# Start-up loads and A transposition split across engines, with a rebalanced Scalar/Vector tail for the last expert pair

A Trainium2 kernel in raw Bass, reviewed for correctness before it was run.

## The reference

~~~python
import numpy as np
import jax
import jax.numpy as jnp
def _softmax(x, axis=-1):
    return jax.nn.softmax(x, axis=axis)
def _gelu(x):
    return jax.nn.gelu(x, approximate=True)
def _silu(x):
    return jax.nn.silu(x)
def _sigmoid(x):
    return jax.nn.sigmoid(x)
def _layernorm(x, axis=-1, eps=1e-05):
    m = jnp.mean(x, axis=axis, keepdims=True)
    v = jnp.var(x, axis=axis, keepdims=True)
    return (x - m) / jnp.sqrt(v + eps)
def _scatter_add(tgt, idx, src, axis=0):
    return tgt.at[idx].add(src)
def _segment_sum(src, seg, n):
    return jax.ops.segment_sum(src, seg, n)
kernel_name = 'mk_adaln_ffn_d1_seqx_r4_321f85'
def setup_inputs(seed: int=0):
    np.random.seed(seed)
    _w = jnp.asarray
    def _rec_inputs():
        import jax
        import jax.numpy as jnp
        _rk = jax.random.key(seed)
        x = -0.000125 + 0.9999 * jax.random.normal(jax.random.fold_in(_rk, 1), (8, 256, 1024), jnp.float32)
        _lenS = 256 - jax.random.randint(jax.random.fold_in(_rk, 7), (8,), 0, max(1, 256 // 4) + 1, jnp.int32)
        _lenS2 = 256 - jax.random.randint(jax.random.fold_in(_rk, 8), (8,), 0, max(1, 256 // 4) + 1, jnp.int32)
        itok_B_3_7 = jax.random.randint(jax.random.fold_in(_rk, 11), (8,), 3, 8, jnp.int32)
        return (x, itok_B_3_7)
    x, itok_B_3_7 = _rec_inputs()
    def _L0_cond_setup():
        import jax, jax.numpy as jnp
        import numpy as np
        RANK = 16
        ALPHA = 16.0
        SCALING = ALPHA / RANK
        N_ADAPTERS = 8
        IN_F = 1024
        OUT_F = 1024
        BATCH = 4
        SEQ = 512
        key = jax.random.key(seed)
        kx, ka, kb, ki = jax.random.split(key, 4)
        x = jax.random.normal(kx, (BATCH, SEQ, IN_F), dtype=jnp.float32)
        A = jax.random.normal(ka, (N_ADAPTERS, OUT_F, RANK), dtype=jnp.float32) * 0.02
        B = jax.random.normal(kb, (N_ADAPTERS, RANK, IN_F), dtype=jnp.float32) * 0.02
        adapter_ids = jax.random.randint(ki, (BATCH,), 0, N_ADAPTERS, dtype=jnp.int32)
        return {'x': x, 'A': A, 'B': B, 'adapter_ids': adapter_ids}
    _L0_cond_all = _L0_cond_setup()
    _L0_cond_in = {k: v for k, v in _L0_cond_all.items() if k in ('A', 'B')}
    del _L0_cond_all
    def _L0_ffn_setup():
        import jax, jax.numpy as jnp
        import numpy as np
        TOP_K = 2
        key = jax.random.key(seed)
        k1, k2, k3 = jax.random.split(key, 3)
        B, S, H, O, E = (32, 1, 1024, 1024, 8)
        x = jax.random.normal(k1, (B, S, H), dtype=jnp.float32)
        gate_w = jax.random.normal(k2, (H, E), dtype=jnp.float32) * 0.02
        expert_w = jax.random.normal(k3, (E, H, O), dtype=jnp.float32) * 0.02
        return {'x': x, 'gate_w': gate_w, 'expert_w': expert_w}
    _L0_ffn_all = _L0_ffn_setup()
    _L0_ffn_in = {k: v for k, v in _L0_ffn_all.items() if k in ('gate_w', 'expert_w')}
    del _L0_ffn_all
    return {'x': x, 'itok_B_3_7': itok_B_3_7, 'L0_cond_A': _L0_cond_in['A'], 'L0_cond_B': _L0_cond_in['B'], 'L0_ffn_gate_w': _L0_ffn_in['gate_w'], 'L0_ffn_expert_w': _L0_ffn_in['expert_w']}
def reference(x, itok_B_3_7, L0_cond_A, L0_cond_B, L0_ffn_gate_w, L0_ffn_expert_w):
    import jax
    import jax.numpy as jnp
    def _L0_cond_ref(x, A, B, adapter_ids):
        import jax, jax.numpy as jnp
        import numpy as np
        RANK = 16
        ALPHA = 16.0
        SCALING = ALPHA / RANK
        N_ADAPTERS = 8
        IN_F = 1024
        OUT_F = 1024
        BATCH = 4
        SEQ = 512
        B_sel = B[adapter_ids]
        A_sel = A[adapter_ids]
        Bx = jnp.einsum('bni,bri->bnr', x, B_sel)
        out = jnp.einsum('bnr,bor->bno', Bx, A_sel)
        return out * SCALING
    def _L0_ffn_ref(x, gate_w, expert_w):
        import jax, jax.numpy as jnp
        import numpy as np
        TOP_K = 2
        E = expert_w.shape[0]
        gate_logits = jnp.einsum('bsh,he->bse', x, gate_w)
        top_vals, top_idx = jax.lax.top_k(gate_logits, TOP_K)
        probs = jax.nn.softmax(top_vals, axis=-1)
        onehot = jax.nn.one_hot(top_idx, E, dtype=x.dtype)
        w_e = jnp.einsum('bsk,bske->bse', probs, onehot)
        expert_out = jnp.einsum('bsh,eho->bseo', x, expert_w)
        out = jnp.einsum('bseo,bse->bso', expert_out, w_e)
        return out
    x = x + _L0_ffn_ref(_L0_cond_ref(x, L0_cond_A, L0_cond_B, itok_B_3_7), L0_ffn_gate_w, L0_ffn_expert_w)
    return x
_drawn_inputs = setup_inputs
def setup_inputs(seed=0):
    import zlib
    import numpy as np
    out = dict(_drawn_inputs(seed))
    spreads = {}
    factors = {}
    for name, (base, spread) in spreads.items():
        noise = np.random.default_rng([zlib.crc32(name.encode()), seed]).standard_normal(out[name].shape)
        drawn = base * np.exp(spread * noise) if base else spread * noise
        out[name] = jnp.asarray(drawn.astype(out[name].dtype))
    for name, factor in factors.items():
        out[name] = (out[name] * factor).astype(out[name].dtype)
    return out
~~~

## The kernel before

This version passed the check below.

~~~python
from contextlib import ExitStack
import concourse.bass as bass
from concourse import mybir
P = 128
Q = 32
F32 = mybir.dt.float32
I32 = mybir.dt.int32
U32 = mybir.dt.uint32
ALU = mybir.AluOpType
ACT = mybir.ActivationFunctionType
AX_X = mybir.AxisListType.X
TOP = 2
LANES8 = 8
DMA = 16
ROUTE_OPS = 15
GAP_OP = 5
PICK_STEPS = 5
LAG = 2
WARM_UP = 16
def adaln_ffn(nc, x, ids, A, B, gate_w, W, out):
    NB, S, D = x.shape
    NA, H, R = A.shape
    E, _, O = W.shape
    J = S // P
    C = D // P
    CG = C // 2
    K = H // P
    HALF = K // 2
    N = 512
    BLOCKS = O // N
    PAIRS = E // 2
    STEPS = BLOCKS * E
    RG = R + E
    BANKS = 4
    QUADS = P // Q
    assert RG <= Q and C % QUADS == 0
    assert NA * R == P and E * R == P and 2 * R == Q and NB == E and E == LANES8 and J == 2 and BLOCKS == 2
    x_dram = x.rearrange("b (p j) i -> p b j i", j=J)
    out_dram = out.rearrange("b (p j) o -> p b j o", j=J)
    A_dram = A.rearrange("a (p k) r -> p a (k r)", k=K)
    W_dram = W.rearrange("e (p k) o -> p e k o", k=K)
    gate_dram = gate_w.rearrange("(p k) e -> p (k e)", k=K)
    with ExitStack() as ctx:
        def sb(name, shape, dt=F32):
            return ctx.enter_context(nc.sbuf_tensor(name, shape, dt))
        def bank(name, shape):
            return ctx.enter_context(nc.psum_tensor(name, shape, F32))
        def sem(name):
            return ctx.enter_context(nc.semaphore(name))
        ids_sb = sb("ids_sb", [P, NB], I32)
        ids_f = sb("ids_f", [P, NB])
        odd_i = sb("odd_i", [P, NB], I32)
        odd_f = sb("odd_f", [P, NB])
        ident = sb("ident", [P, P])
        row_no = sb("row_no", [P, 1])
        count_up = sb("count_up", [P, R])
        other = sb("other", [P, E])
        row_of = sb("row_of", [P, NB])
        pick = sb("pick", [P, NB * R + NB * E])
        picked = sb("picked", [P, NB])
        slot_expert = sb("slot_expert", [P, NB, E])
        A_sb = sb("A_sb", [P, NA, K * R])
        A_T = [sb(f"A_T{v}", [P, K, P]) for v in range(2)]
        B_sb = sb("B_sb", [P, D])
        gate_sb = sb("gate_sb", [P, K * E])
        BG = sb("BG", [P, NB, C, Q])
        BG_now = [sb(f"BG_now{q}", [P, C, Q]) for q in range(2)]
        fold = sb("fold", [P, RG])
        W_sb = [sb(f"W_sb{n}", [P, HALF, N]) for n in range(4)]
        M_sb = sb("M_sb", [P, BLOCKS * NA, N])
        x_in = [sb(f"x_in{q}", [P, J, D]) for q in range(2)]
        x_keep = sb("x_keep", [P, NB, J, D])
        xT = sb("xT", [P, C, J * P])
        BxT = sb("BxT", [P, J * P])
        Bx = [sb(f"Bx{q}", [P, J, RG]) for q in range(2)]
        top = sb("top", [P, J, LANES8])
        top_no = sb("top_no", [P, J, LANES8], U32)
        top_nof = sb("top_nof", [P, J, TOP])
        gap = sb("gap", [P, J])
        exp_gap = sb("exp_gap", [P, J])
        total = sb("total", [P, J])
        prob = sb("prob", [P, J, TOP])
        hot = sb("hot", [P, J, TOP, E])
        w_e = sb("w_e", [P, J, E])
        G = [sb(f"G{q}", [P, J, E, R]) for q in range(2)]
        GT = sb("GT", [P, NB, J * P])
        GT_now = [sb(f"GT_now{q}", [P, J, P]) for q in range(2)]
        ps_P = bank("ps_P", [P, BANKS, N])
        ps_X = [bank(f"ps_X{g}", [P, N]) for g in range(2)]
        ps_B = [bank(f"ps_B{q}", [P, N]) for q in range(2)]
        BX_AT = J * P
        ps_F = [ps_X, ps_B]
        BG_banks = (ps_P[:, 2, :], ps_P[:, 3, :], ps_B[1], ps_B[0])
        A_landed = sem("A_landed")
        B_landed = sem("B_landed")
        ids_landed = sem("ids_landed")
        gate_landed = sem("gate_landed")
        x_landed = [sem(f"x_landed{q}") for q in range(2)]
        W_landed = [sem(f"W_landed{n}") for n in range(4)]
        zeroed = sem("zeroed")
        fold_made = sem("fold_made")
        consts_made = sem("consts_made")
        A_turned = sem("A_turned")
        picks = sem("picks")
        AG_done = sem("AG_done")
        BG_done = sem("BG_done")
        BG_copied = sem("BG_copied")
        xT_done = sem("xT_done")
        xT_copied = [sem(f"xT_copied{g}") for g in range(2)]
        BG_staged = sem("BG_staged")
        BxT_done = sem("BxT_done")
        BxT_copied = sem("BxT_copied")
        x_kept = sem("x_kept")
        Bx_done = sem("Bx_done")
        routed = sem("routed")
        exp_done = sem("exp_done")
        GT_done = sem("GT_done")
        GT_copied = sem("GT_copied")
        GT_staged = sem("GT_staged")
        W_used = sem("W_used")
        slots_freed = sem("slots_freed")
        odd_rows = sem("odd_rows")
        even_rows = sem("even_rows")
        last_wholes = sem("last_wholes")
        F_done = sem("F_done")
        F_added = sem("F_added")
        stored = [sem(f"stored{blk}") for blk in range(2)]
        block = ctx.enter_context(nc.Block())
        def whole(copy, pair, j, odd_adapter):
            blk, i = pair // PAIRS, pair % PAIRS
            n = (2 * pair + (0 if odd_adapter else 1)) % BANKS
            return copy(M_sb[Q * i:Q * i + Q, blk * NA + 2 * j + odd_adapter, :], ps_P[Q * j:Q * j + Q, n, :])
        def first_half(copy, pair, j, odd_adapter):
            blk, i = pair // PAIRS, pair % PAIRS
            n = (2 * pair + (1 if odd_adapter else 0)) % BANKS
            return copy(M_sb[Q * i:Q * i + R, blk * NA + 2 * j + odd_adapter, :], ps_P[Q * j:Q * j + R, n, :])
        def store(engine, b, blk):
            columns = slice(blk * N, (blk + 1) * N)
            engine.dma_start(out_dram[:, bass.ds(b, 1), :, columns].rearrange("p b j n -> p (b j) n"),
                             x_keep[:, bass.ds(b, 1), :, columns].rearrange("p b j n -> p (b j) n")
                             ).then_inc(stored[blk], DMA)
        @block.sync
        def _(sp):
            def place(trip, q):
                step = trip * 2 + q
                return step & (E - 1), ((step >> (E.bit_length() - 1)) & (BLOCKS - 1)) * N
            def load_W(e, column, q, half):
                n = 2 * q + half
                sp.dma_start(W_sb[n][:],
                             W_dram[:, bass.ds(e, 1), half * HALF:(half + 1) * HALF, bass.ds(column, N)]
                             .rearrange("p e k o -> p (e k) o")).then_inc(W_landed[n], DMA)
            def load_x(b, q):
                sp.dma_start(x_in[q][:], x_dram[:, bass.ds(b, 1)].rearrange("p b j i -> p (b j) i")
                             ).then_inc(x_landed[q], DMA)
            def load_ahead(trip, with_x):
                for q in range(2):
                    e, column = (sp.snap(v) for v in place(trip, q))
                    for half in range(2):
                        sp.wait_ge(W_used, trip * 4 + (2 * q + half - 3))
                        sp.sem_inc(slots_freed, 1)
                        load_W(e, column, q, half)
                    if with_x:
                        b = trip * 2 + q
                        sp.wait_ge(x_kept, b - 1)
                        sp.sem_inc(slots_freed, 1)
                        sp.wait_ge(xT_done, b * (2 * J) - 2 * J)
                        sp.sem_inc(slots_freed, 1)
                        load_x(b, q)
            sp.dma_start(A_sb[:], A_dram).then_inc(A_landed, DMA)
            load_W(0, 0, 0, 0)
            sp.dma_start(gate_sb[:], gate_dram).then_inc(gate_landed, DMA)
            sp.dma_start(B_sb[:], B.rearrange("a r i -> (a r) i")).then_inc(B_landed, DMA)
            load_W(0, 0, 0, 1)
            load_x(0, 0)
            load_W(1, 0, 1, 0)
            load_W(1, 0, 1, 1)
            load_x(1, 1)
            with sp.Fori(1, PAIRS) as trip:
                load_ahead(trip, True)
            with sp.Fori(PAIRS, STEPS // 2) as trip:
                load_ahead(trip, False)
            for blk, first in ((0, NB - LAG - 2), (1, NB)):
                with sp.Fori(first, NB * (blk + 1)) as u:
                    sp.wait_ge(F_added, u * J + J)
                    sp.sem_inc(slots_freed, 1)
                    store(sp, u - blk * NB, blk)
            sp.wait_ge(stored[0], NB * DMA)
            sp.wait_ge(stored[1], NB * DMA)
        @block.gpsimd
        def _(pool):
            nc.gpsimd.memset(ident[:], 0.0).then_inc(zeroed, 1)
            nc.gpsimd.memset(fold[:], 0.0).then_inc(zeroed, 1)
            pool.wait_ge(zeroed, 2)
            nc.gpsimd.affine_select(out=ident[:], in_=ident[:], compare_op=ALU.not_equal, fill=1.0, base=0,
                                    pattern=[[-1, P]], channel_multiplier=1).then_inc(consts_made, 1)
            nc.gpsimd.iota(row_no[:], pattern=[[0, 1]], base=0, channel_multiplier=1,
                           allow_small_or_imprecise_dtypes=True).then_inc(consts_made, 1)
            nc.gpsimd.iota(count_up[:], pattern=[[1, R]], base=0, channel_multiplier=0,
                           allow_small_or_imprecise_dtypes=True).then_inc(consts_made, 1)
            for half, value in enumerate((1.0, -1.0)):
                nc.gpsimd.memset(other[:].rearrange("p (i h) -> p i h", h=2)[:, :, half], value).then_inc(consts_made, 1)
            nc.gpsimd.memset(BG[:, :, :, RG:], 0.0).then_inc(zeroed, 1)
            for n in range(QUADS):
                nc.gpsimd.affine_select(out=fold[:], in_=fold[:], compare_op=ALU.not_equal, fill=1.0, base=-n * Q,
                                        pattern=[[-1, RG]], channel_multiplier=1).then_inc(fold_made, 1)
                pool.wait_ge(fold_made, n + 1)
            pool.wait_ge(zeroed, 3)
            def stage_BG(b, q):
                nc.gpsimd.tensor_copy(BG_now[q][:].rearrange("p c n -> p (c n)"),
                                      BG[:, bass.ds(b, 1), :, :].rearrange("p b c n -> p (b c n)")).then_inc(BG_staged, 1)
            def keep_x(trip, q):
                pool.wait_ge(x_landed[q], trip * DMA + DMA)
                nc.gpsimd.tensor_copy(x_keep[:, bass.ds(trip * 2 + q, 1), :, :].rearrange("p b j i -> p (b j) i"),
                                      x_in[q][:]).then_inc(x_kept, 1)
            pool.wait_ge(BG_copied, 2 * len(BG_banks))
            for q in range(2):
                stage_BG(q, q)
                keep_x(0, q)
            with pool.Fori(1, NB // 2) as trip:
                for q in range(2):
                    pool.wait_ge(BxT_done, trip * 2 + (q - 1))
                    stage_BG(trip * 2 + q, q)
                    keep_x(trip, q)
        @block.scalar
        def _(act):
            act.dma_start(ids_sb[:], ids.rearrange("(a b) -> a b", a=1).to_broadcast([P, NB])).then_inc(ids_landed, DMA)
            def copy_BG():
                for n, ps in enumerate(BG_banks):
                    act.wait_ge(BG_done, n + 1)
                    v = ps[:, 0:2 * (P + NB * E)].rearrange("p (c n) -> p c n", c=2)
                    nc.scalar.copy(BG[:, :, 2 * n:2 * n + 2, 0:R],
                                   v[:, :, 0:P].rearrange("p c (b r) -> p b c r", b=NB)).then_inc(BG_copied, 1)
                    nc.scalar.copy(BG[:, :, 2 * n:2 * n + 2, R:RG],
                                   v[:, :, P:].rearrange("p c (b e) -> p b c e", b=NB)).then_inc(BG_copied, 1)
            def copy_xT(b, j):
                act.wait_ge(xT_done, (b * J + j) * 2 + 1)
                nc.scalar.copy(xT[:, 0:CG, j * P:(j + 1) * P],
                               ps_X[0][:].rearrange("p (c t) -> p c t", c=CG)).then_inc(xT_copied[0], 1)
            def odd_adapters(pair, part):
                if part is whole:
                    act.wait_ge(W_used, 4 * pair + 4)
                else:
                    act.wait_ge(odd_rows, 2 * pair + 1)
                    act.wait_ge(even_rows, 2 * pair + 1)
                for j in range(PAIRS):
                    last = part(nc.scalar.copy, pair, j, 1)
                last.then_inc(odd_rows, 1)
            def odd_adapters_after(step):
                if step >= 1:
                    odd_adapters((step - 1) // 2, whole if step % 2 else first_half)
            def copy_GT(b):
                act.wait_ge(GT_done, b + 1)
                nc.scalar.copy(GT[:, b, :], ps_B[b % 2][:, 0:J * P]).then_inc(GT_copied, 1)
            def exps(b):
                act.wait_ge(routed, b * ROUTE_OPS + GAP_OP)
                nc.scalar.activation(exp_gap[:], gap[:], ACT.Exp).then_inc(exp_done, 1)
            def copy_BxT(b):
                act.wait_ge(BxT_done, b + 1)
                nc.scalar.copy(BxT[:], ps_B[b % 2][:, 0:J * P]).then_inc(BxT_copied, 1)
            def stage_GT(u):
                if u >= 2:
                    act.wait_ge(F_done, (u - 1) * J)
                nc.scalar.copy(GT_now[u % 2][:].rearrange("p j t -> p (j t)"), GT[:, u % NB, :]).then_inc(GT_staged, 1)
            copy_BG()
            for b in range(NB):
                if b:
                    copy_BxT(b - 1)
                copy_xT(b, 0)
                if b:
                    exps(b - 1)
                odd_adapters_after(b)
                copy_xT(b, 1)
                if b:
                    copy_GT(b - 1)
            copy_BxT(NB - 1)
            exps(NB - 1)
            odd_adapters_after(E)
            copy_GT(NB - 1)
            act.wait_ge(GT_copied, NB)
            for step in range(E + 1, STEPS - 1):
                odd_adapters_after(step)
                u = step - E - LAG
                if u + 1 >= 0:
                    stage_GT(u + 1)
                if u - 1 >= 0:
                    act.wait_ge(F_added, u * J)
                    store(act, u - 1, 0)
            pair = STEPS // 2 - 1
            act.wait_ge(W_used, 4 * pair + 2)
            for j in range(PAIRS):
                last = whole(nc.scalar.copy, pair, j, 1)
            last.then_inc(odd_rows, 1)
            act.wait_ge(odd_rows, 2 * pair + 1)
            stage_GT(NB - LAG)
            for j in range(PAIRS):
                act.wait_ge(last_wholes, j + 1)
                last = first_half(nc.scalar.copy, pair, j, 1)
            stage_GT(NB - LAG + 1)
            for j in range(PAIRS // 2, PAIRS):
                last = first_half(nc.scalar.copy, pair, j, 0)
            last.then_inc(odd_rows, 1)
            for u in range(NB, 2 * NB):
                stage_GT(u)
        @block.vector
        def _(dve):
            done = [0]
            def pick_step(ins):
                done[0] += 1
                ins.then_inc(picks, 1)
                dve.wait_ge(picks, done[0])
            dve.wait_ge(A_landed, DMA)
            turned = A_sb[:].rearrange("p (j h) (k r) -> p k j h r", h=2, k=K)
            nc.vector.tensor_copy(A_T[0][:].rearrange("p k (a r) -> p k a r", a=NA),
                                  A_sb[:].rearrange("p a (k r) -> p k a r", k=K)).then_inc(A_turned, 1)
            for h in range(2):
                nc.vector.tensor_copy(A_T[1][:].rearrange("p k (j h r) -> p k j h r", h=2, r=R)[:, :, :, h, :],
                                      turned[:, :, :, 1 - h, :]).then_inc(A_turned, 1)
            dve.wait_ge(consts_made, 5)
            dve.wait_ge(ids_landed, DMA)
            pick_step(nc.vector.tensor_copy(ids_f[:], ids_sb[:]))
            pick_step(nc.vector.tensor_scalar(row_of[:], ids_f[:], float(-R), row_no[:, 0:1], ALU.mult, ALU.add))
            pick_r = pick[:, 0:NB * R].rearrange("p (b r) -> p b r", b=NB)
            pick_step(nc.vector.tensor_tensor(pick_r, row_of[:].unsqueeze(2).to_broadcast([P, NB, R]),
                                              count_up[:].unsqueeze(1).to_broadcast([P, NB, R]), ALU.is_equal))
            pick_step(nc.vector.tensor_reduce(picked[:], pick_r, AX_X, ALU.add))
            dve.wait_ge(AG_done, 1)
            pick_step(nc.vector.tensor_tensor(pick[:, NB * R:].rearrange("p (b e) -> p b e", b=NB),
                                              ps_B[0][:, 0:E].unsqueeze(1).to_broadcast([P, NB, E]),
                                              picked[:].unsqueeze(2).to_broadcast([P, NB, E]), ALU.mult))
            assert done[0] == PICK_STEPS
            pick_step(nc.vector.tensor_scalar(odd_i[:], ids_sb[:], 1, None, ALU.bitwise_and))
            pick_step(nc.vector.tensor_copy(odd_f[:], odd_i[:]))
            pick_step(nc.vector.tensor_tensor(slot_expert[:], odd_f[:].unsqueeze(2).to_broadcast([P, NB, E]),
                                              other[:].unsqueeze(1).to_broadcast([P, NB, E]), ALU.mult))
            pick_step(nc.vector.tensor_tensor(slot_expert[:], slot_expert[:],
                                              count_up[:, 0:E].unsqueeze(1).to_broadcast([P, NB, E]), ALU.add))
            def copy_xT(b, j):
                dve.wait_ge(xT_done, (b * J + j) * 2 + 2)
                nc.vector.tensor_copy(xT[:, CG:, j * P:(j + 1) * P],
                                      ps_X[1][:].rearrange("p (c t) -> p c t", c=CG)).then_inc(xT_copied[1], 1)
            def route(b):
                q = b % 2
                n = [0]
                def step(ins):
                    n[0] += 1
                    ins.then_inc(routed, 1)
                def steps_done():
                    dve.wait_ge(routed, b * ROUTE_OPS + n[0])
                dve.wait_ge(Bx_done, b + 1)
                step(nc.vector.tensor_copy(Bx[q][:],
                                           ps_B[q][:, BX_AT:BX_AT + J * RG].rearrange("p (j n) -> p j n", j=J)))
                steps_done()
                step(nc.vector.memset(total[:], 1.0))
                for j in range(J):
                    step(nc.vector.max(top[:, j, :], Bx[q][:, j, R:RG]))
                steps_done()
                step(nc.vector.tensor_tensor(gap[:], top[:, :, 1], top[:, :, 0], ALU.subtract))
                for j in range(J):
                    step(nc.vector.max_index(top_no[:, j, :], top[:, j, :], Bx[q][:, j, R:RG]))
                steps_done()
                step(nc.vector.tensor_copy(top_nof[:], top_no[:, :, 0:TOP]))
                steps_done()
                hot_jk = hot[:].rearrange("p j k e -> p (j k) e")
                step(nc.vector.tensor_tensor(hot_jk,
                                             slot_expert[:, b, :].unsqueeze(1).to_broadcast([P, J * TOP, E]),
                                             top_nof[:].rearrange("p j k -> p (j k)").unsqueeze(2)
                                             .to_broadcast([P, J * TOP, E]), ALU.is_equal))
                dve.wait_ge(exp_done, b + 1)
                step(nc.vector.tensor_tensor(total[:], total[:], exp_gap[:], ALU.add))
                steps_done()
                step(nc.vector.reciprocal(prob[:, :, 0], total[:]))
                steps_done()
                step(nc.vector.tensor_tensor(prob[:, :, 1], prob[:, :, 0], exp_gap[:], ALU.mult))
                steps_done()
                step(nc.vector.tensor_tensor(hot_jk, hot_jk, prob[:].rearrange("p j k -> p (j k)").unsqueeze(2)
                                             .to_broadcast([P, J * TOP, E]), ALU.mult))
                steps_done()
                step(nc.vector.tensor_tensor(w_e[:], hot[:, :, 0, :], hot[:, :, 1, :], ALU.add))
                steps_done()
                for j in range(J):
                    last = nc.vector.tensor_tensor(G[q][:, j, :, :],
                                                   Bx[q][:, j, 0:R].unsqueeze(1).to_broadcast([P, E, R]),
                                                   w_e[:, j, :].unsqueeze(2).to_broadcast([P, E, R]), ALU.mult)
                step(last)
                assert n[0] == ROUTE_OPS
            def even_adapters(pair, part):
                if part is whole:
                    dve.wait_ge(W_used, 4 * pair + 4)
                else:
                    dve.wait_ge(even_rows, 2 * pair + 1)
                    dve.wait_ge(odd_rows, 2 * pair + 1)
                for j in range(PAIRS):
                    last = part(nc.vector.tensor_copy, pair, j, 0)
                last.then_inc(even_rows, 1)
            def even_adapters_after(step):
                if step >= 1:
                    even_adapters((step - 1) // 2, whole if step % 2 else first_half)
            def add(u, q, blk):
                b = u - blk * NB
                for j in range(J):
                    dve.wait_ge(F_done, u * J + (j + 1))
                    v = x_keep[:, bass.ds(b, 1), j, blk * N:(blk + 1) * N].rearrange("p b n -> p (b n)")
                    nc.vector.tensor_tensor(v, v, ps_F[q][j][:], ALU.add).then_inc(F_added, 1)
            for b in range(NB):
                copy_xT(b, 0)
                if b:
                    route(b - 1)
                even_adapters_after(b)
                copy_xT(b, 1)
            route(NB - 1)
            even_adapters_after(E)
            dve.wait_ge(x_kept, NB)
            for step in range(E + 1, STEPS - 1):
                even_adapters_after(step)
                if step - E >= LAG:
                    add(step - E - LAG, step % 2, 0)
            last_pair = STEPS // 2 - 1
            dve.wait_ge(W_used, 2 * STEPS)
            for j in range(PAIRS):
                whole(nc.vector.tensor_copy, last_pair, j, 0).then_inc(last_wholes, 1)
            dve.wait_ge(last_wholes, PAIRS)
            add(NB - LAG - 1, (NB - LAG - 1) % 2, 0)
            dve.wait_ge(odd_rows, 2 * last_pair + 1)
            for j in range(PAIRS // 2):
                last = first_half(nc.vector.tensor_copy, last_pair, j, 0)
            last.then_inc(even_rows, 1)
            for u in range(NB - LAG, NB):
                add(u, u % 2, 0)
            with dve.Fori(PAIRS, 2 * PAIRS) as trip:
                for q in range(2):
                    add(trip * 2 + q, q, 1)
        @block.tensor
        def _(pe):
            def experts_product(trip, q, half, waits):
                step = trip * 2 + q
                n = 2 * q + half
                out_bank = ps_P[:, bass.ds((trip & 1) * 2 + q, 1), :].rearrange("p b n -> p (b n)")
                if waits and (q, half) == (0, 0):
                    pe.wait_ge(odd_rows, trip * 2 - 2)
                    pe.wait_ge(even_rows, trip * 2 - 2)
                pe.wait_ge(W_landed[n], trip * DMA + DMA)
                for k in range(HALF):
                    kk = half * HALF + k
                    last = nc.tensor.matmul(out_bank, A_T[q][:, kk, :], W_sb[n][:, k, :],
                                            start=(kk == 0), stop=(kk == K - 1))
                last.then_inc(W_used, 1)
            def x_transposes(trip, q, j):
                b = trip * 2 + q
                if j == 0:
                    pe.wait_ge(x_landed[q], trip * DMA + DMA)
                for g in range(2):
                    if not (isinstance(b, int) and b == 0 and j == 0):
                        pe.wait_ge(xT_copied[g], b * J + j)
                    for c in range(CG):
                        cc = g * CG + c
                        last = nc.tensor.transpose(ps_X[g][:, c * P:(c + 1) * P],
                                                   x_in[q][:, j, cc * P:(cc + 1) * P], ident[:])
                    last.then_inc(xT_done, 1)
            def BxT_product(trip, q):
                b = trip * 2 + q
                pe.wait_ge(BG_staged, b + 1)
                for g in range(2):
                    pe.wait_ge(xT_copied[g], b * J + J)
                if not (isinstance(trip, int) and trip == 0):
                    pe.wait_ge(GT_copied, b - 1)
                for c in range(C):
                    n = c % QUADS
                    last = nc.tensor.matmul(ps_B[q][n * Q:(n + 1) * Q, 0:J * P], BG_now[q][:, c, :], xT[:, c, :],
                                            start=(c < QUADS), stop=(c >= C - QUADS), tile_position=(0, n * Q))
                last.then_inc(BxT_done, 1)
            def Bx_product(b, q):
                pe.wait_ge(BxT_copied, b + 1)
                for j in range(J):
                    last = nc.tensor.matmul(ps_B[q][:, BX_AT + j * RG:BX_AT + (j + 1) * RG],
                                            BxT[:, j * P:(j + 1) * P], fold[:], start=True, stop=True)
                last.then_inc(Bx_done, 1)
            def g_transposes(b, q):
                pe.wait_ge(routed, b * ROUTE_OPS + ROUTE_OPS)
                for j in range(J):
                    last = nc.tensor.transpose(ps_B[q][:, j * P:(j + 1) * P],
                                               G[q][:, j, :, :].rearrange("p e r -> p (e r)"), ident[:])
                last.then_inc(GT_done, 1)
            def x_step(trip, q, first):
                experts = (trip, 1) if q == 0 else (trip + 1, 0)
                x_transposes(trip, q, 0)
                if not first:
                    Bx_product(trip * 2 + (q - 1), 1 - q)
                experts_product(*experts, 0, not (isinstance(trip, int) and trip == 0))
                x_transposes(trip, q, 1)
                experts_product(*experts, 1, False)
                if not first:
                    g_transposes(trip * 2 + (q - 1), 1 - q)
                BxT_product(trip, q)
            def final(trip, q, blk, waits):
                u = trip * 2 + q
                a = pe.value_load(ids_sb[0:1, bass.ds(u - blk * NB, 1)], min_val=0, max_val=NA - 1)
                pe.wait_ge(GT_staged, u + 1)
                for j in range(J):
                    if waits:
                        pe.wait_ge(F_added, u * J + (j + 1 - 2 * J))
                    nc.tensor.matmul(ps_F[q][j][:], GT_now[q][:, j, :],
                                     M_sb[:, bass.ds(a + blk * NA, 1), :].rearrange("p b n -> p (b n)"),
                                     start=True, stop=True).then_inc(F_done, 1)
            pe.wait_ge(consts_made, 5)
            for _ in range(WARM_UP):
                nc.tensor.matmul(ps_X[0][:, 0:P], ident[:], ident[:], start=True, stop=True)
            pe.wait_ge(A_turned, 1)
            experts_product(0, 0, 0, False)
            pe.wait_ge(gate_landed, DMA)
            for k in range(K):
                last = nc.tensor.matmul(ps_B[0][:, 0:E], A_T[0][:, k, :], gate_sb[:, k * E:(k + 1) * E],
                                        start=(k == 0), stop=(k == K - 1))
            last.then_inc(AG_done, 1)
            experts_product(0, 0, 1, False)
            pe.wait_ge(B_landed, DMA)
            pe.wait_ge(picks, PICK_STEPS)
            for n, ps in enumerate(BG_banks):
                for c in range(2):
                    at = c * (P + NB * E)
                    last = nc.tensor.matmul(ps[:, at:at + P + NB * E], B_sb[:, (2 * n + c) * P:(2 * n + c + 1) * P],
                                            pick[:], start=True, stop=True)
                last.then_inc(BG_done, 1)
            pe.wait_ge(A_turned, 3)
            pe.wait_ge(fold_made, QUADS)
            for q in range(2):
                x_step(0, q, q == 0)
            with pe.Fori(1, PAIRS) as trip:
                for q in range(2):
                    x_step(trip, q, False)
            Bx_product(NB - 1, 1)
            for half in range(2):
                experts_product(PAIRS, 1, half, True)
            g_transposes(NB - 1, 1)
            def block1_trip(trip, final_waits):
                for q in range(2):
                    for half in range(2):
                        experts_product(trip, q, half, True)
                    final(trip - (PAIRS + LAG // 2), q, 0, final_waits)
            pe.wait_ge(ids_landed, DMA)
            block1_trip(PAIRS + 1, False)
            with pe.Fori(PAIRS + 2, 2 * PAIRS) as trip:
                block1_trip(trip, True)
            for q in range(2):
                final(PAIRS - 1, q, 0, True)
            pe.wait_ge(odd_rows, STEPS)
            pe.wait_ge(even_rows, STEPS - 1)
            with pe.Fori(PAIRS, 2 * PAIRS) as trip:
                for q in range(2):
                    final(trip, q, 1, True)
def kernel(x, itok_B_3_7, L0_cond_A, L0_cond_B, L0_ffn_gate_w, L0_ffn_expert_w):
    import numpy as np
    import concourse.bacc as bacc
    from concourse.bass_utils import run_bass_kernel_spmd
    nc = bacc.Bacc("TRN2", target_bir_lowering=False, num_devices=1)
    given = {"x": x, "ids": itok_B_3_7, "A": L0_cond_A, "B": L0_cond_B, "gate_w": L0_ffn_gate_w,
             "W": L0_ffn_expert_w}
    arrays, args = {}, []
    for name, a in given.items():
        a = np.ascontiguousarray(a)
        arrays[f"{name}_dram"] = a
        args.append(nc.dram_tensor(f"{name}_dram", a.shape, mybir.dt.from_np(a.dtype), kind="ExternalInput").ap())
    result = nc.dram_tensor("out_dram", arrays["x_dram"].shape, F32, kind="ExternalOutput").ap()
    adaln_ffn(nc, *args, result)
    r = run_bass_kernel_spmd(nc, [arrays], core_ids=[0])
    return r.results[0]["out_dram"]
~~~

## The change

The change shortens the start and the tail of the kernel. The rearranged copies of A are made half by VectorE and half by ScalarE, the first W load is cut in two so that the first matmuls can begin earlier, and the gate product moves ahead of the expert products. At the end of the x phase the last Bx product and G transposes are interleaved with expert products. The last pair's row copies are shared so that ScalarE and VectorE finish the second block of M sooner.

~~~diff
--- before.py
+++ after.py
@@ -15,9 +15,10 @@
 ROUTE_OPS = 15
 GAP_OP = 5
 PICK_STEPS = 5
 LAG = 2
-WARM_UP = 16
+BEGIN = 2
+WARM_UP = 8
 def adaln_ffn(nc, x, ids, A, B, gate_w, W, out):
     NB, S, D = x.shape
     NA, H, R = A.shape
     E, _, O = W.shape
@@ -96,12 +97,13 @@
         ids_landed = sem("ids_landed")
         gate_landed = sem("gate_landed")
         x_landed = [sem(f"x_landed{q}") for q in range(2)]
         W_landed = [sem(f"W_landed{n}") for n in range(4)]
+        W_begun = sem("W_begun")
         zeroed = sem("zeroed")
         fold_made = sem("fold_made")
         consts_made = sem("consts_made")
-        A_turned = sem("A_turned")
+        A_turned = [sem(f"A_turned{half}") for half in range(2)]
         picks = sem("picks")
         AG_done = sem("AG_done")
         BG_done = sem("BG_done")
         BG_copied = sem("BG_copied")
@@ -138,8 +140,16 @@
             columns = slice(blk * N, (blk + 1) * N)
             engine.dma_start(out_dram[:, bass.ds(b, 1), :, columns].rearrange("p b j n -> p (b j) n"),
                              x_keep[:, bass.ds(b, 1), :, columns].rearrange("p b j n -> p (b j) n")
                              ).then_inc(stored[blk], DMA)
+        def turn_A(copy, half):
+            chunks = slice(half * HALF, (half + 1) * HALF)
+            copy(A_T[0][:, chunks, :].rearrange("p k (a r) -> p k a r", a=NA),
+                 A_sb[:].rearrange("p a (k r) -> p k a r", k=K)[:, chunks]).then_inc(A_turned[half], 1)
+            swapped = A_T[1][:].rearrange("p k (j h r) -> p k j h r", h=2, r=R)
+            given = A_sb[:].rearrange("p (j h) (k r) -> p k j h r", h=2, k=K)
+            for h in range(2):
+                copy(swapped[:, chunks, :, h, :], given[:, chunks, :, 1 - h, :]).then_inc(A_turned[half], 1)
         @block.sync
         def _(sp):
             def place(trip, q):
                 step = trip * 2 + q
@@ -166,12 +176,12 @@
                         sp.wait_ge(xT_done, b * (2 * J) - 2 * J)
                         sp.sem_inc(slots_freed, 1)
                         load_x(b, q)
             sp.dma_start(A_sb[:], A_dram).then_inc(A_landed, DMA)
-            load_W(0, 0, 0, 0)
-            sp.dma_start(gate_sb[:], gate_dram).then_inc(gate_landed, DMA)
+            sp.dma_start(W_sb[0][:, 0:BEGIN, :], W_dram[:, 0, 0:BEGIN, 0:N]).then_inc(W_begun, DMA)
+            sp.dma_start(W_sb[0][:, BEGIN:, :], W_dram[:, 0, BEGIN:HALF, 0:N]).then_inc(W_landed[0], DMA)
+            load_W(0, 0, 0, 1)
             sp.dma_start(B_sb[:], B.rearrange("a r i -> (a r) i")).then_inc(B_landed, DMA)
-            load_W(0, 0, 0, 1)
             load_x(0, 0)
             load_W(1, 0, 1, 0)
             load_W(1, 0, 1, 1)
             load_x(1, 1)
@@ -222,8 +232,9 @@
                     stage_BG(trip * 2 + q, q)
                     keep_x(trip, q)
         @block.scalar
         def _(act):
+            act.dma_start(gate_sb[:], gate_dram).then_inc(gate_landed, DMA)
             act.dma_start(ids_sb[:], ids.rearrange("(a b) -> a b", a=1).to_broadcast([P, NB])).then_inc(ids_landed, DMA)
             def copy_BG():
                 for n, ps in enumerate(BG_banks):
                     act.wait_ge(BG_done, n + 1)
@@ -260,8 +271,10 @@
             def stage_GT(u):
                 if u >= 2:
                     act.wait_ge(F_done, (u - 1) * J)
                 nc.scalar.copy(GT_now[u % 2][:].rearrange("p j t -> p (j t)"), GT[:, u % NB, :]).then_inc(GT_staged, 1)
+            act.wait_ge(A_landed, DMA)
+            turn_A(nc.scalar.copy, 1)
             copy_BG()
             for b in range(NB):
                 if b:
                     copy_BxT(b - 1)
@@ -274,12 +287,13 @@
                     copy_GT(b - 1)
             copy_BxT(NB - 1)
             exps(NB - 1)
             odd_adapters_after(E)
-            copy_GT(NB - 1)
-            act.wait_ge(GT_copied, NB)
             for step in range(E + 1, STEPS - 1):
                 odd_adapters_after(step)
+                if step == E + 1:
+                    copy_GT(NB - 1)
+                    act.wait_ge(GT_copied, NB)
                 u = step - E - LAG
                 if u + 1 >= 0:
                     stage_GT(u + 1)
                 if u - 1 >= 0:
@@ -289,15 +303,17 @@
             act.wait_ge(W_used, 4 * pair + 2)
             for j in range(PAIRS):
                 last = whole(nc.scalar.copy, pair, j, 1)
             last.then_inc(odd_rows, 1)
+            act.wait_ge(W_used, 4 * pair + 4)
+            for j in range(1, PAIRS):
+                whole(nc.scalar.copy, pair, j, 0).then_inc(last_wholes, 1)
             act.wait_ge(odd_rows, 2 * pair + 1)
-            stage_GT(NB - LAG)
-            for j in range(PAIRS):
-                act.wait_ge(last_wholes, j + 1)
+            for j in range(1, PAIRS):
                 last = first_half(nc.scalar.copy, pair, j, 1)
             stage_GT(NB - LAG + 1)
-            for j in range(PAIRS // 2, PAIRS):
+            act.wait_ge(last_wholes, PAIRS - 1)
+            for j in range(2, PAIRS):
                 last = first_half(nc.scalar.copy, pair, j, 0)
             last.then_inc(odd_rows, 1)
             for u in range(NB, 2 * NB):
                 stage_GT(u)
@@ -308,14 +324,9 @@
                 done[0] += 1
                 ins.then_inc(picks, 1)
                 dve.wait_ge(picks, done[0])
             dve.wait_ge(A_landed, DMA)
-            turned = A_sb[:].rearrange("p (j h) (k r) -> p k j h r", h=2, k=K)
-            nc.vector.tensor_copy(A_T[0][:].rearrange("p k (a r) -> p k a r", a=NA),
-                                  A_sb[:].rearrange("p a (k r) -> p k a r", k=K)).then_inc(A_turned, 1)
-            for h in range(2):
-                nc.vector.tensor_copy(A_T[1][:].rearrange("p k (j h r) -> p k j h r", h=2, r=R)[:, :, :, h, :],
-                                      turned[:, :, :, 1 - h, :]).then_inc(A_turned, 1)
+            turn_A(nc.vector.tensor_copy, 0)
             dve.wait_ge(consts_made, 5)
             dve.wait_ge(ids_landed, DMA)
             pick_step(nc.vector.tensor_copy(ids_f[:], ids_sb[:]))
             pick_step(nc.vector.tensor_scalar(row_of[:], ids_f[:], float(-R), row_no[:, 0:1], ALU.mult, ALU.add))
@@ -415,16 +426,16 @@
                 if step - E >= LAG:
                     add(step - E - LAG, step % 2, 0)
             last_pair = STEPS // 2 - 1
             dve.wait_ge(W_used, 2 * STEPS)
-            for j in range(PAIRS):
-                whole(nc.vector.tensor_copy, last_pair, j, 0).then_inc(last_wholes, 1)
+            whole(nc.vector.tensor_copy, last_pair, 0, 0).then_inc(last_wholes, 1)
+            dve.wait_ge(odd_rows, 2 * last_pair + 1)
+            first_half(nc.vector.tensor_copy, last_pair, 0, 1)
             dve.wait_ge(last_wholes, PAIRS)
-            add(NB - LAG - 1, (NB - LAG - 1) % 2, 0)
-            dve.wait_ge(odd_rows, 2 * last_pair + 1)
-            for j in range(PAIRS // 2):
+            for j in range(2):
                 last = first_half(nc.vector.tensor_copy, last_pair, j, 0)
             last.then_inc(even_rows, 1)
+            add(NB - LAG - 1, (NB - LAG - 1) % 2, 0)
             for u in range(NB - LAG, NB):
                 add(u, u % 2, 0)
             with dve.Fori(PAIRS, 2 * PAIRS) as trip:
                 for q in range(2):
@@ -437,10 +448,14 @@
                 out_bank = ps_P[:, bass.ds((trip & 1) * 2 + q, 1), :].rearrange("p b n -> p (b n)")
                 if waits and (q, half) == (0, 0):
                     pe.wait_ge(odd_rows, trip * 2 - 2)
                     pe.wait_ge(even_rows, trip * 2 - 2)
-                pe.wait_ge(W_landed[n], trip * DMA + DMA)
+                first = isinstance(step, int) and step == 0 and half == 0
+                if not first:
+                    pe.wait_ge(W_landed[n], trip * DMA + DMA)
                 for k in range(HALF):
+                    if first and k == BEGIN:
+                        pe.wait_ge(W_landed[n], DMA)
                     kk = half * HALF + k
                     last = nc.tensor.matmul(out_bank, A_T[q][:, kk, :], W_sb[n][:, k, :],
                                             start=(kk == 0), stop=(kk == K - 1))
                 last.then_inc(W_used, 1)
@@ -503,39 +518,43 @@
                                      start=True, stop=True).then_inc(F_done, 1)
             pe.wait_ge(consts_made, 5)
             for _ in range(WARM_UP):
                 nc.tensor.matmul(ps_X[0][:, 0:P], ident[:], ident[:], start=True, stop=True)
-            pe.wait_ge(A_turned, 1)
-            experts_product(0, 0, 0, False)
             pe.wait_ge(gate_landed, DMA)
             for k in range(K):
+                if k % HALF == 0:
+                    pe.wait_ge(A_turned[k // HALF], 1)
                 last = nc.tensor.matmul(ps_B[0][:, 0:E], A_T[0][:, k, :], gate_sb[:, k * E:(k + 1) * E],
                                         start=(k == 0), stop=(k == K - 1))
             last.then_inc(AG_done, 1)
-            experts_product(0, 0, 1, False)
+            pe.wait_ge(W_begun, DMA)
+            for half in range(2):
+                experts_product(0, 0, half, False)
             pe.wait_ge(B_landed, DMA)
             pe.wait_ge(picks, PICK_STEPS)
             for n, ps in enumerate(BG_banks):
                 for c in range(2):
                     at = c * (P + NB * E)
                     last = nc.tensor.matmul(ps[:, at:at + P + NB * E], B_sb[:, (2 * n + c) * P:(2 * n + c + 1) * P],
                                             pick[:], start=True, stop=True)
                 last.then_inc(BG_done, 1)
-            pe.wait_ge(A_turned, 3)
+            for half in range(2):
+                pe.wait_ge(A_turned[half], 3)
             pe.wait_ge(fold_made, QUADS)
             for q in range(2):
                 x_step(0, q, q == 0)
             with pe.Fori(1, PAIRS) as trip:
                 for q in range(2):
                     x_step(trip, q, False)
+            experts_product(PAIRS, 1, 0, True)
             Bx_product(NB - 1, 1)
-            for half in range(2):
-                experts_product(PAIRS, 1, half, True)
-            g_transposes(NB - 1, 1)
+            experts_product(PAIRS, 1, 1, True)
             def block1_trip(trip, final_waits):
                 for q in range(2):
-                    for half in range(2):
-                        experts_product(trip, q, half, True)
+                    experts_product(trip, q, 0, True)
+                    if not final_waits and q == 0:
+                        g_transposes(NB - 1, 1)
+                    experts_product(trip, q, 1, True)
                     final(trip - (PAIRS + LAG // 2), q, 0, final_waits)
             pe.wait_ge(ids_landed, DMA)
             block1_trip(PAIRS + 1, False)
             with pe.Fori(PAIRS + 2, 2 * PAIRS) as trip:
~~~

## The check

The check is the build for the chip, then a run in the instruction-level simulator with its race detector on. The run must end, and the outputs must be finite and agree with the reference within bounds. The ways it can end:

A. it passes
B. a data race: two accesses to the same memory (SBUF, PSUM or DRAM) that nothing orders, a PSUM bank conflict among them
C. a semaphore race: a wait that different increments can meet, or an increment or clear that is not ordered with a wait and can change what the wait sees
D. deadlock or hang: instructions wait on each other for ever, whether the build finds the cycle, the simulator stops, or the run times out
E. NaN or inf turns up in an output or on the way
F. wrong values: finite, but they differ from the reference by more than the check allows
G. a read of memory that was never written or still holds another tile's data, or an access out of bounds
H. the build refuses the kernel: no space, an operand or instruction that the hardware rules do not allow, or a check of the builder such as low-precision accumulation
I. the chip stops the program with an error

## The review, before the run

**Start-up, checked.**
- `turn_A` writes disjoint k halves of `A_T`. VectorE increments `A_turned[0]` and ScalarE `A_turned[1]`, three times each.
- The gate product waits for 1 on each half, which covers `A_T[0]`. Both reach 3 before step 1 uses `A_T[1]`. Both copying engines wait on `A_landed`. The sliced views agree: [128,4,8,16] and [128,4,4,16].
- `W_sb[0]`: chunks 0–1 are covered by `W_begun`, chunks 2–3 by `W_landed[0]` at `k == BEGIN`. `W_landed[0]` still gains 16 per trip. The next load of that slot waits for `W_used` ≥ 1, after both waits.
- `ps_B[0]`: gate product, `AG_done`, pick, `picks` ≥ 5, then the B products. This is ordered.

**Middle, checked.**
- Step 9 now surrounds `Bx_product(7)`. ScalarE's `copy_BxT(7)` precedes its wait for `W_used` ≥ 20, so there is no cycle.
- `g_transposes(7)` follows the first half of step 10. That step needs both row counters at 8, and neither increment needs anything that ScalarE does after its wait on `GT_done`.
- `copy_GT(7)` and the wait `GT_copied` ≥ 8 still precede `stage_GT(0)`. `final` u=1, which overwrites `ps_B`, needs `GT_staged` ≥ 2.

**Tail copies, pair 7.**
- Bank 3, quadrant 0 is read by VectorE alone, and quadrants 1–3 by ScalarE alone.
- Bank 2 is read by ScalarE's wholes up to `odd_rows` = 15. After that VectorE takes quadrants 0–1 and ScalarE 2–3. The Trainium skill's PSUM page treats different quadrants of one bank as safe together, and the old tail relied on that too.
- VectorE's `first_half(..., 0, 1)` waits for `odd_rows` = 15. Its even halves wait for all four `last_wholes`.
- The final counts are `odd_rows` 16 and `even_rows` 15, as PE expects.

**Doubtful: `act.wait_ge(last_wholes, PAIRS - 1)`.** ScalarE adds three increments and VectorE one, with no order between them. The value 3 can therefore mean VectorE's copy plus ScalarE's j=1 and j=2, with j=3 still unfinished. ScalarE then overwrites rows of the j=3 slot. A strict semaphore check could object here, before the end of the run. In practice three more copies and `stage_GT(7)` lie between, so the count should already be 4.

**Least trusted: the count of `GT_staged`.** `stage_GT` is the only incrementer, once per call.
- The ScalarE loop runs steps 9 to 14 with `u = step - E - LAG`, so `stage_GT(u + 1)` stages 0 to 5. That is six.
- The old tail called `stage_GT(NB - LAG)` and `stage_GT(NB - LAG + 1)`, which are 6 and 7. The new tail keeps only `stage_GT(NB - LAG + 1)`.
- `for u in range(NB, 2 * NB)` stages eight more.
- The total was 16. It is now 15.

PE runs `final` for u = 0 to 15, each with `pe.wait_ge(GT_staged, u + 1)`.
- At u=6 the wait for 7 is met by `stage_GT(7)`, which fills `GT_now[1]`. The matmul reads `GT_now[0]`, which still holds batch 4, so batch 6 of block 0 would be wrong.
- At u=7 the wait for 8 is met by `stage_GT(8)`, which only needs `F_done` ≥ 14. From there each wait is met by the following stage, so progress continues and buffer reuse stays ordered.
- `stage_GT(15)` needs `F_done` ≥ 28 and raises `GT_staged` to 15, which admits u=14.
- At u=15 PE needs 16, and ScalarE has no stage left. `F_done` stops at 30. VectorE waits for 31 in `add`, and SP waits for `F_added` ≥ 32 before its last store.

The kernel therefore cannot end. The wrong batch is never compared, because the run stops first. Layouts and shapes are otherwise unchanged, and no read of unwritten memory was found.

Chances: A 2%, B 5%, C 27%, D 60%, E 1%, F 3%, G 1%, H 1%, I 0%.

Forecast: D

## The result

The version failed with a semaphore race.

~~~text
SemaphoreRace: Activation (I-577) waits for semaphore $137 last_wholes >= 3, which can be met by DVE (I-969) (incremented it to 1), Activation (I-567) (incremented it to 2), Activation (I-568) (incremented it to 3) and also by Activation (I-567) (incremented it to 2), Activation (I-568) (incremented it to 3), Activation (I-569) (incremented it to 4): on hardware the wait may pass after either.
~~~

## The repair

A later version passed the same check. Against the failing version:

~~~diff
--- before.py
+++ after.py
@@ -40,7 +40,7 @@
     out_dram = out.rearrange("b (p j) o -> p b j o", j=J)
     A_dram = A.rearrange("a (p k) r -> p a (k r)", k=K)
     W_dram = W.rearrange("e (p k) o -> p e k o", k=K)
-    gate_dram = gate_w.rearrange("(p k) e -> p (k e)", k=K)
+    gate_dram = gate_w.rearrange("(p k) e -> p k e", k=K)
     with ExitStack() as ctx:
         def sb(name, shape, dt=F32):
             return ctx.enter_context(nc.sbuf_tensor(name, shape, dt))
@@ -63,7 +63,9 @@
         A_sb = sb("A_sb", [P, NA, K * R])
         A_T = [sb(f"A_T{v}", [P, K, P]) for v in range(2)]
         B_sb = sb("B_sb", [P, D])
-        gate_sb = sb("gate_sb", [P, K * E])
+        gate_sb = sb("gate_sb", [P, K, E])
+        gate_wide = sb("gate_wide", [P, K, Q])
+        AG_T = sb("AG_T", [P, P])
         BG = sb("BG", [P, NB, C, Q])
         BG_now = [sb(f"BG_now{q}", [P, C, Q]) for q in range(2)]
         fold = sb("fold", [P, RG])
@@ -104,6 +106,9 @@
         consts_made = sem("consts_made")
         A_turned = [sem(f"A_turned{half}") for half in range(2)]
         picks = sem("picks")
+        gate_widened = sem("gate_widened")
+        AG_T_done = sem("AG_T_done")
+        AG_T_copied = sem("AG_T_copied")
         AG_done = sem("AG_done")
         BG_done = sem("BG_done")
         BG_copied = sem("BG_copied")
@@ -141,14 +146,16 @@
             engine.dma_start(out_dram[:, bass.ds(b, 1), :, columns].rearrange("p b j n -> p (b j) n"),
                              x_keep[:, bass.ds(b, 1), :, columns].rearrange("p b j n -> p (b j) n")
                              ).then_inc(stored[blk], DMA)
-        def turn_A(copy, half):
+        def turn_A(copy, half, version):
             chunks = slice(half * HALF, (half + 1) * HALF)
-            copy(A_T[0][:, chunks, :].rearrange("p k (a r) -> p k a r", a=NA),
-                 A_sb[:].rearrange("p a (k r) -> p k a r", k=K)[:, chunks]).then_inc(A_turned[half], 1)
-            swapped = A_T[1][:].rearrange("p k (j h r) -> p k j h r", h=2, r=R)
-            given = A_sb[:].rearrange("p (j h) (k r) -> p k j h r", h=2, k=K)
-            for h in range(2):
-                copy(swapped[:, chunks, :, h, :], given[:, chunks, :, 1 - h, :]).then_inc(A_turned[half], 1)
+            if version == 0:
+                copy(A_T[0][:, chunks, :].rearrange("p k (a r) -> p k a r", a=NA),
+                     A_sb[:].rearrange("p a (k r) -> p k a r", k=K)[:, chunks]).then_inc(A_turned[half], 1)
+            else:
+                swapped = A_T[1][:].rearrange("p k (j h r) -> p k j h r", h=2, r=R)
+                given = A_sb[:].rearrange("p (j h) (k r) -> p k j h r", h=2, k=K)
+                for h in range(2):
+                    copy(swapped[:, chunks, :, h, :], given[:, chunks, :, 1 - h, :]).then_inc(A_turned[half], 1)
         @block.sync
         def _(sp):
             def place(trip, q):
@@ -200,7 +207,8 @@
         def _(pool):
             nc.gpsimd.memset(ident[:], 0.0).then_inc(zeroed, 1)
             nc.gpsimd.memset(fold[:], 0.0).then_inc(zeroed, 1)
-            pool.wait_ge(zeroed, 2)
+            nc.gpsimd.memset(gate_wide[:], 0.0).then_inc(zeroed, 1)
+            pool.wait_ge(zeroed, 3)
             nc.gpsimd.affine_select(out=ident[:], in_=ident[:], compare_op=ALU.not_equal, fill=1.0, base=0,
                                     pattern=[[-1, P]], channel_multiplier=1).then_inc(consts_made, 1)
             nc.gpsimd.iota(row_no[:], pattern=[[0, 1]], base=0, channel_multiplier=1,
@@ -214,7 +222,7 @@
                 nc.gpsimd.affine_select(out=fold[:], in_=fold[:], compare_op=ALU.not_equal, fill=1.0, base=-n * Q,
                                         pattern=[[-1, RG]], channel_multiplier=1).then_inc(fold_made, 1)
                 pool.wait_ge(fold_made, n + 1)
-            pool.wait_ge(zeroed, 3)
+            pool.wait_ge(zeroed, 4)
             def stage_BG(b, q):
                 nc.gpsimd.tensor_copy(BG_now[q][:].rearrange("p c n -> p (c n)"),
                                       BG[:, bass.ds(b, 1), :, :].rearrange("p b c n -> p (b c n)")).then_inc(BG_staged, 1)
@@ -273,7 +281,13 @@
                     act.wait_ge(F_done, (u - 1) * J)
                 nc.scalar.copy(GT_now[u % 2][:].rearrange("p j t -> p (j t)"), GT[:, u % NB, :]).then_inc(GT_staged, 1)
             act.wait_ge(A_landed, DMA)
-            turn_A(nc.scalar.copy, 1)
+            turn_A(nc.scalar.copy, 1, 0)
+            act.wait_ge(gate_landed, DMA)
+            act.wait_ge(zeroed, 3)
+            nc.scalar.copy(gate_wide[:, :, 0:E], gate_sb[:]).then_inc(gate_widened, 1)
+            turn_A(nc.scalar.copy, 1, 1)
+            act.wait_ge(AG_T_done, 1)
+            nc.scalar.copy(AG_T[:], ps_B[1][:, 0:P]).then_inc(AG_T_copied, 1)
             copy_BG()
             for b in range(NB):
                 if b:
@@ -286,8 +300,8 @@
                 if b:
                     copy_GT(b - 1)
             copy_BxT(NB - 1)
+            odd_adapters_after(E)
             exps(NB - 1)
-            odd_adapters_after(E)
             for step in range(E + 1, STEPS - 1):
                 odd_adapters_after(step)
                 if step == E + 1:
@@ -304,12 +318,13 @@
             for j in range(PAIRS):
                 last = whole(nc.scalar.copy, pair, j, 1)
             last.then_inc(odd_rows, 1)
+            stage_GT(NB - LAG)
             act.wait_ge(W_used, 4 * pair + 4)
             for j in range(1, PAIRS):
                 whole(nc.scalar.copy, pair, j, 0).then_inc(last_wholes, 1)
             act.wait_ge(odd_rows, 2 * pair + 1)
             for j in range(1, PAIRS):
-                last = first_half(nc.scalar.copy, pair, j, 1)
+                first_half(nc.scalar.copy, pair, j, 1)
             stage_GT(NB - LAG + 1)
             act.wait_ge(last_wholes, PAIRS - 1)
             for j in range(2, PAIRS):
@@ -325,7 +340,8 @@
                 ins.then_inc(picks, 1)
                 dve.wait_ge(picks, done[0])
             dve.wait_ge(A_landed, DMA)
-            turn_A(nc.vector.tensor_copy, 0)
+            for version in range(2):
+                turn_A(nc.vector.tensor_copy, 0, version)
             dve.wait_ge(consts_made, 5)
             dve.wait_ge(ids_landed, DMA)
             pick_step(nc.vector.tensor_copy(ids_f[:], ids_sb[:]))
@@ -418,8 +434,8 @@
                     route(b - 1)
                 even_adapters_after(b)
                 copy_xT(b, 1)
+            even_adapters_after(E)
             route(NB - 1)
-            even_adapters_after(E)
             dve.wait_ge(x_kept, NB)
             for step in range(E + 1, STEPS - 1):
                 even_adapters_after(step)
@@ -427,10 +443,11 @@
                     add(step - E - LAG, step % 2, 0)
             last_pair = STEPS // 2 - 1
             dve.wait_ge(W_used, 2 * STEPS)
-            whole(nc.vector.tensor_copy, last_pair, 0, 0).then_inc(last_wholes, 1)
+            whole(nc.vector.tensor_copy, last_pair, 0, 0).then_inc(even_rows, 1)
             dve.wait_ge(odd_rows, 2 * last_pair + 1)
             first_half(nc.vector.tensor_copy, last_pair, 0, 1)
-            dve.wait_ge(last_wholes, PAIRS)
+            dve.wait_ge(last_wholes, 1)
+            dve.wait_ge(even_rows, 2 * last_pair + 1)
             for j in range(2):
                 last = first_half(nc.vector.tensor_copy, last_pair, j, 0)
             last.then_inc(even_rows, 1)
@@ -519,16 +536,20 @@
             pe.wait_ge(consts_made, 5)
             for _ in range(WARM_UP):
                 nc.tensor.matmul(ps_X[0][:, 0:P], ident[:], ident[:], start=True, stop=True)
-            pe.wait_ge(gate_landed, DMA)
+            pe.wait_ge(gate_widened, 1)
             for k in range(K):
                 if k % HALF == 0:
                     pe.wait_ge(A_turned[k // HALF], 1)
-                last = nc.tensor.matmul(ps_B[0][:, 0:E], A_T[0][:, k, :], gate_sb[:, k * E:(k + 1) * E],
-                                        start=(k == 0), stop=(k == K - 1))
-            last.then_inc(AG_done, 1)
+                n = k % QUADS
+                last = nc.tensor.matmul(ps_B[1][n * Q:(n + 1) * Q, 0:P], gate_wide[:, k, :], A_T[0][:, k, :],
+                                        start=(k < QUADS), stop=(k >= K - QUADS), tile_position=(0, n * Q))
+            last.then_inc(AG_T_done, 1)
             pe.wait_ge(W_begun, DMA)
-            for half in range(2):
-                experts_product(0, 0, half, False)
+            experts_product(0, 0, 0, False)
+            pe.wait_ge(AG_T_copied, 1)
+            pe.wait_ge(fold_made, QUADS)
+            nc.tensor.matmul(ps_B[0][:, 0:E], AG_T[:], fold[:, 0:E], start=True, stop=True).then_inc(AG_done, 1)
+            experts_product(0, 0, 1, False)
             pe.wait_ge(B_landed, DMA)
             pe.wait_ge(picks, PICK_STEPS)
             for n, ps in enumerate(BG_banks):
@@ -539,7 +560,6 @@
                 last.then_inc(BG_done, 1)
             for half in range(2):
                 pe.wait_ge(A_turned[half], 3)
-            pe.wait_ge(fold_made, QUADS)
             for q in range(2):
                 x_step(0, q, q == 0)
             with pe.Fori(1, PAIRS) as trip:
@@ -562,7 +582,7 @@
             for q in range(2):
                 final(PAIRS - 1, q, 0, True)
             pe.wait_ge(odd_rows, STEPS)
-            pe.wait_ge(even_rows, STEPS - 1)
+            pe.wait_ge(even_rows, STEPS)
             with pe.Fori(PAIRS, 2 * PAIRS) as trip:
                 for q in range(2):
                     final(trip, q, 1, True)
~~~

## Which parts matter

Each of these was run through the same check:

- only the part of the repair at lines 43 to 66 (from `gate_dram = gate_w.rearrange("(p k) e -> p (k e)", k=K)`) of the failing version: was refused by the build ("AssertionError: matmul output free dimension mismatch: expected 64 (rhs free dimension), but got 8 /   line 584, in kernel: adaln_ffn(nc, *args, result) /   line 445, in adaln_ffn: @block.tensor")
- the repair without its part at lines 421 to 522 (from `route(NB - 1)`) of the failing version: failed with a data race ("RaceCondition: Single-core race (core 0) / READ(gate_wide) without proper synchronization with prior op WRITE(gate_wide) which is Activation instruction #4, but this READ is only synchronized with Activation instructions through #0. / Prior Instruction I-374 : ACT TensorCopy wait:S[zeroed]>=3 out=[dt.float32@gate_wide_set:[[256, 128], [32, 8], [1, 8]]] in=[dt.float32@gate_sb_set:[[64, 128], [1, 64]]]  update:S[gate_widened]++1")
- the repair without its part at lines 526 to 565 (from `last = nc.tensor.matmul(ps_B[0][:, 0:E], A_T[0][:, k, :], gate_sb[:, k`) of the failing version: was refused by the build ("AssertionError: matmul output free dimension mismatch: expected 64 (rhs free dimension), but got 8 /   line 599, in kernel: adaln_ffn(nc, *args, result) /   line 460, in adaln_ffn: @block.tensor")

## Why

**The fault.** `last_wholes` has two incrementers in the failing version. VectorE raises it once, in `whole(nc.vector.tensor_copy, last_pair, 0, 0).then_inc(last_wholes, 1)`. ScalarE raises it three times, in `for j in range(1, PAIRS): whole(nc.scalar.copy, pair, j, 0).then_inc(last_wholes, 1)`. The total is 4.

VectorE's `dve.wait_ge(last_wholes, PAIRS)` asks for all four, so only one set meets it. ScalarE's `act.wait_ge(last_wholes, PAIRS - 1)` asks for 3 of 4, and nothing orders VectorE's increment against ScalarE's. The message lists two sets that reach 3:
- DVE I-969 with Activation I-567 and I-568;
- Activation I-567, I-568 and I-569. This listing ends at 4, so VectorE's increment had already been counted.

By code order I-567 to I-569 are the wholes for j=1, 2 and 3. The copies behind the wait are `first_half(nc.scalar.copy, pair, j, 0)` for j=2 and j=3. They rewrite the first R rows that the wholes of the same j wrote. The wait must therefore mean that ScalarE's own wholes have finished. Under the first set, j=3 may still be open.

The version before was not ambiguous. Only VectorE raised `last_wholes` there, in order.

**The repair.** VectorE's whole now raises `even_rows`. ScalarE alone raises `last_wholes`, so the unchanged wait for 3 means j=1, 2 and 3. This cures the ambiguity rather than hiding it. Two other changes follow from the move:
- `dve.wait_ge(last_wholes, 1)` with `dve.wait_ge(even_rows, 2 * last_pair + 1)` covers the even wholes j=1 and j=0, the two that VectorE's even first halves overwrite. The old target 4 could no longer be reached (not run).
- `pe.wait_ge(even_rows, STEPS)` replaces 15 by 16. The whole for j=0 now takes the count to 15, so the old target could pass before VectorE's even first halves were done (not run).

**A second fault, hidden by the first.** The failing version dropped `stage_GT(NB - LAG)`. The ScalarE loop stages 0 to 5, the tail stages 7, and the last loop stages 8 to 15, so `GT_staged` ends at 15. PE runs `final` for u = 0 to 15, and its last `pe.wait_ge(GT_staged, u + 1)` needs 16. In code order ScalarE's last increment, `stage_GT(15)`, is already spent when PE stands at that wait, so no holder is left to release it. The repair restores the line. This is a count, not run: the simulator reported the semaphore race first.

**Not connected with the message.** This covers the `gate_wide` and `AG_T` product, the `version` argument of `turn_A`, the new order of `exps`, `route` and the step E copies, and the dropped `last =`.

**What the part runs show.** None of them separates the semaphore lines.
- The part at 43 to 66 alone, and the repair without 526 to 565, were refused by the build over matmul shapes in the gate product.
- The repair without 421 to 522 also lacked VectorE's tail lines. It failed with a data race on `gate_wide`, because PE still waited on `gate_landed`.

They show that these parts of the gate rewrite depend on one another. The attribution of the semaphore repair rests on the message and the code. The lines of the printed repair that bear on the reported race are VectorE's tail lines with the changed PE wait. By the code, raising ScalarE's target from `PAIRS - 1` to `PAIRS` would also leave one set that meets the wait (not run). Restoring `stage_GT(NB - LAG)` would also be needed to pass (not run).

## On a chip

Harm from the ambiguous wait is possible by the tool's account, which says the wait may pass after either set on hardware, but by the code it is unlikely: three ScalarE copies and the copy in `stage_GT(7)` lie between the whole for j=3 and the wait, and the Trainium skill's PSUM page calls the ScalarE queue strict FIFO. No chip run is shown. The separate shortfall of `GT_staged`, by count, would leave PE waiting for ever.

## The review in hindsight

The review named the cause and chose another letter. It quoted `act.wait_ge(last_wholes, PAIRS - 1)`, gave the very mix of VectorE's copy with ScalarE's j=1 and j=2, and said a check "could object here, before the end of the run".

The step that went wrong was "In practice three more copies and `stage_GT(7)` lie between, so the count should already be 4." That judges likely timing. The case listed is a wait that different increments can meet, and two unordered engines with a target of 3 out of 4 fulfil it whatever the timing.

The order of the code pointed to which fault the run would meet first. ScalarE reaches this wait before `for u in range(NB, 2 * NB)`, while the starved PE wait is at u=15, so the race was due earlier.

The count of `GT_staged` holds by arithmetic and the repair restores the dropped call, but no run isolates it.

## What to carry to other kernels

When work that raised a semaphore from one engine is shared between two, recheck every wait on it: a target below the total can be met by different mixes and may no longer say which writes are done. Give each engine its own semaphore, then redo every target on both, as the repair did with `last_wholes` and `even_rows`. When two faults stand in one change, place their waits in code order, on one engine or along the chain of waits that links the engines, to judge which the run reaches first, and judge a semaphore race by which increments can meet the wait, not by likely timing.
